# A change to a kernel

A Trainium2 kernel in Tile. Each change is traced through the code before it is run; then its result is given, and at the end why.

## The inputs

From the reference program:

~~~python
kernel_name = 'mk_macaron_d2_jaxref_r8_4ce686'
~~~

The reference program's inputs, by name, type and shape:

~~~text
L0_attn_x: float32 [16, 512, 128]
L0_attn_Wq_down: float32 [128, 1024]
L0_attn_Wk_down: float32 [128, 1024]
L0_attn_Wv_down: float32 [128, 1024]
L0_attn_Wq_up_c: float32 [64, 4]
L0_attn_Wq_up_e: float32 [64, 4]
L0_attn_Wk_up_c: float32 [64, 4]
L0_attn_Wk_up_e: float32 [64, 4]
L0_attn_Wv_up: float32 [64, 8]
L0_attn_Wc: float32 [128, 128]
L0_ffn_gamma_light: float32 [128]
L0_ffn_wq_light: float32 [128, 512]
L0_ffn_wkv_light: float32 [128, 1024]
L0_ffn_wo_light: float32 [512, 128]
L0_ffn_q_routing_token: float32 [128]
L0_ffn_kv_routing_token: float32 [128]
L0_ffn_gamma_heavy: float32 [128]
L0_ffn_wq_heavy: float32 [128, 512]
L0_ffn_wkv_heavy: float32 [1024, 128]
L0_ffn_wo_heavy: float32 [512, 128]
L1_attn_in_proj_weight: float32 [384, 128]
L1_attn_in_proj_bias: float32 [384]
L1_attn_logit_scale: float32 [16, 1, 1]
L1_attn_head_scale: float32 [16, 1, 1]
L1_attn_out_w: float32 [128, 128]
L1_attn_out_b: float32 [128]
L1_ffn_router_weight: float32 [64, 128]
L1_ffn_expert_bias: float32 [64]
L1_ffn_w1: float32 [64, 128, 64]
L1_ffn_w2: float32 [64, 64, 128]
L1_ffn_sw1: float32 [256, 128]
L1_ffn_sw2: float32 [128, 256]
~~~

## The kernel

This version passes the check below. Parts that the changes do not touch are left out, as marked.

~~~python
import math
from contextlib import ExitStack, contextmanager
import concourse.bass as bass
import concourse.tile as tile
from concourse.ap import dram_disjoint_views
from concourse import mybir
from concourse.masks import make_identity
from concourse._compat import with_exitstack
F32 = mybir.dt.float32
FR = mybir.dt.float32r
BF = mybir.dt.bfloat16
I32 = mybir.dt.int32
# ... lines 13 to 16 left out
AX = mybir.AxisListType
PSUM = bass.MemoryType.PSUM
DRAM = bass.MemoryType.DRAM
ET = mybir.EngineType
# ... lines 21 to 26 stand in the diff
T = 512
NW = T // P
D = 128
EPS = 1e-5
def spread(lists, shares=None):
    shares = shares or [1.0] * len(lists)
    todo = sorted(((k + 0.5) / len(l) * shares[i], i, k) for i, l in enumerate(lists) for k in range(len(l)))
    for _, i, k in todo:
        lists[i][k]()
class Kern:
    def __init__(self, tc, ctx, A, out, stop=6):
# ... lines 38 to 41 left out
        self.dram = ctx.enter_context(tc.tile_pool(name="dram", bufs=1, space=DRAM))
# ... lines 43 to 45 left out
    def ordered(self, *engines):
        traced = self.nc.cur_bb.bb.instructions
        last = traced[-1]
        yield
        traced = self.nc.cur_bb.bb.instructions
        start = next(k for k in reversed(range(len(traced))) if traced[k] is last) + 1
# ... lines 52 to 61 left out
    def psum(self, tag, bufs, shape=(P, 512), dt=F32):
        self.n += 1
        return self.ps.tile(list(shape), dt, tag=tag, name=f"{tag}_{self.n}", bufs=bufs)
    def t(self, pool, shape, dt, tag, bufs=None):
        self.n += 1
        return pool.tile(list(shape), dt, tag=tag, name=f"{tag}_{self.n}", bufs=bufs)
# ... lines 68 to 75 left out
    def setup(self):
        nc, tc, A = self.nc, self.tc, self.A
        c = self.const
        self.ident = c.tile([P, P], F32, name="ident")
        make_identity(nc, self.ident)
        nc.scalar.preload_act_table_set("natural_log_exp_and_others")
        self.x = []
        for b in range(NB):
# ... lines 84 to 86 left out
            self.x.append(xb)
    def stats(self, bs, rms, ws=range(NW)):
        nc = self.nc
        tiles = [(b, w) for b in bs for w in ws]
        n = len(tiles)
        st = self.t(self.sm, [P, n, 6], F32, f"st{n}", 2)
        mv = self.t(self.sm, [P, n, 2], F32, f"mv{n}")
        for i, (b, w) in enumerate(tiles):
# ... lines 95 to 97 left out
        v = self.t(self.sm, [P, k, n], F32, f"v{k}{n}")
        y = self.t(self.sm, [P, k, n], F32, f"y{k}{n}")
        z = self.t(self.sm, [P, k, n], F32, f"z{k}{n}")
        nc.vector.tensor_scalar(v[:, 0, :], mv[:, :, 1], EPS, None, op0=ALU.add)
        if rms:
            u = self.t(self.sm, [P, n], F32, f"u{n}")
            nc.vector.reciprocal(u, v[:, 0, :])
            nc.vector.tensor_mul(u, u, mv[:, :, 1])
            nc.vector.tensor_scalar(v[:, 1, :], u, 1e-24 / D, 2.0 ** 40, op0=ALU.max, op1=ALU.mult)
# ... lines 107 to 110 left out
        nc.vector.tensor_scalar(z, z, -0.5, 1.5, op0=ALU.mult, op1=ALU.add)
        nc.vector.tensor_mul(y, y, z)
        mean, rstd = mv[:, :, 0], y[:, 0, :]
        if not rms:
            return mean, rstd, None
        cs = self.t(self.sm, [P, n], F32, f"cs{n}")
        nc.vector.scalar_tensor_tensor(cs, rstd, 2.0 ** 20, y[:, 1, :], op0=ALU.mult, op1=ALU.mult)
        su = self.t(self.sm, [P, n], F32, f"su{n}")
        nc.vector.scalar_tensor_tensor(su, v[:, 1, :], 2.0 ** -20, y[:, 1, :], op0=ALU.mult, op1=ALU.mult)
        return mean, cs, su
    def ffn_weights(self):
        nc, tc, A, c = self.nc, self.tc, self.A, self.const
        self.W = {}
        with tc.tile_pool(name="wprep", bufs=2, reuse_waits="tile") as wp:
            for kind in ("light", "heavy"):
# ... lines 126 to 137 left out
                for g in range(2):
                    pq = self.psum("s", 2, (64, 512))
# ... lines 140 to 151 left out
                else:
# ... lines 153 to 156 left out
                    for g in range(2):
                        pv = self.psum("s", 2)
# ... lines 159 to 167 left out
                for g in range(2):
                    pm = self.psum("s", 2)
# ... lines 170 to 208 left out
    def ffn_front(self, st, b):
        nc = self.nc
        L = {}
        def norm():
            mean, cs, su = self.stats([b], True)
            L["xh"] = xh = self.t(self.pool, [P, NW, D], F32, "pr", 4)
            for w in range(NW):
                nc.vector.tensor_scalar(xh[:, w, :], self.x[b][:, w, :], mean[:, w:w + 1], cs[:, w:w + 1], op0=ALU.subtract, op1=ALU.mult)
            nc.sync.dma_start(st["xd"][b * T:(b + 1) * T, :].rearrange("(w p) d -> p w d", p=P), xh)
            for r in range(2):
                nc.vector.tensor_copy(st["su"][:, r, b * NW:(b + 1) * NW], su)
        def turn():
            pt = self.psum("tr", 2)
            for w in range(NW):
                nc.tensor.transpose(pt[:, w * P:(w + 1) * P], L["xh"][:, w, :], self.ident)
            L["xT"] = self.t(self.pool, [P, T], F32, "pT", 3)
            nc.scalar.copy(L["xT"], pt)
# ... lines 226 to 233 left out
    def route(self, st):
# ... lines 235 to 237 left out
        bank = self.psum("sm", 1)
        steps = []
        def begin():
            nc.tensor.transpose(bank[:, 0:P], st["su"].rearrange("p r t -> p (r t)"), self.ident)
            R["s"] = self.t(p, [P, P], F32, "rt_s", 1)
            nc.vector.tensor_mul(R["s"], st["s"], bank[:, 0:P])
            R["mx"] = self.t(p, [P, 1], F32, "rt_mx", 1)
            nc.vector.tensor_reduce(R["mx"], R["s"], axis=AX.X, op=ALU.max)
        def begin2():
            pm = bank[0:1, P:2 * P]
# ... lines 248 to 277 left out
        def keys():
            key = self.t(p, [P, P], F32, "rt_key", 1)
# ... lines 280 to 315 left out
        steps = [begin, begin2, begin3]
# ... lines 317 to 321 left out
    def soft(self, U, nh, nk, tag):
# ... lines 323 to 326 left out
        sm = self.t(self.sm, [P, nh], F32, f"{tag}sm")
# ... lines 328 to 337 left out
    def turn(self, pr):
        nc = self.nc
        pt = self.psum("tr", 2)
        for i in range(4):
            nc.tensor.transpose(pt[:, i * P:(i + 1) * P], pr[:, i * P:(i + 1) * P], self.ident)
        pT = self.t(self.pool, [P, 512], F32, "pT", 3)
        nc.vector.tensor_copy(pT, pt)
        return pT
    def pf(self):
        return self.psum("pj", 2, (P, D))
    def light(self, st, b):
        nc = self.nc
        W = self.W["light"]
        L = {}
        def begin():
            xh = self.t(self.pool, [P, NW, D], F32, "xhat2", 2)
            nc.sync.dma_start(xh, st["xd"][b * T:(b + 1) * T, :].rearrange("(w p) d -> p w d", p=P))
            pt = self.psum("tr", 2)
            for w in range(NW):
                nc.tensor.transpose(pt[:, w * P:(w + 1) * P], xh[:, w, :], self.ident)
            L["xT"] = (self.t(self.pool, [P, T], FR, "xTh", 2), self.t(self.pool, [P, T], FR, "xTl", 2))
            self.split(L["xT"][0], L["xT"][1], pt)
            L["v"] = {}
        def proj_v(w):
            tw = slice(w * P, (w + 1) * P)
            pv = self.psum("pj", 2)
# ... lines 364 to 366 left out
        def proj_t(g, h):
            if h == 0:
                L["t", g] = (self.t(self.pool, [P, 4, T], FR, "th", 2), self.t(self.pool, [P, 4, T], FR, "tl", 2))
            pj = self.psum("pj", 2)
# ... lines 371 to 377 left out
        def unit(g, w):
# ... lines 379 to 385 left out
            def turn():
                U["pT"] = self.turn(U["p"])
            def av():
# ... lines 389 to 398 left out
                    nc.vector.tensor_copy(L["at"][:, w - 1:w + 1, 2 * g:2 * g + 2, :], po)
            def out():
                if g == 0 or w % 2 == 0:
                    return
                for w1 in (w - 1, w):
                    pf = self.pf()
                    for c in range(4):
                        nc.tensor.matmul(pf, L["at"][:, w1, c, :], W["wo"][:, c, :], start=(c == 0), stop=(c == 3))
# ... lines 407 to 409 left out
    def heavy(self, st, b):
        nc = self.nc
        W = self.W["heavy"]
        L = {}
        def begin():
            loc, gix, sel = st["routed"]
            xg = self.t(self.pool, [P, 3, D], F32, "xg", 3)
            for i, col in enumerate((gix[:, 0, b:b + 1], gix[:, 0, 16 + b:17 + b], gix[:, 1, 16 + b:17 + b])):
                nc.gpsimd.indirect_dma_start(xg[:, i, :], None, st["xd"], bass.IndirectOffsetOnAxis(col, axis=0))
            L["xg"] = xg
            L["oh"] = self.t(self.pool, [P, T], F32, "xhat2", 2)
            nc.vector.tensor_scalar(L["oh"], self.iota, loc[:, b:b + 1], None, op0=ALU.is_equal)
# ... lines 422 to 431 left out
        def proj_v(j):
            pv = self.psum("pj", 2)
# ... lines 434 to 436 left out
        def proj_t(g):
            pj = self.psum("pj", 2)
# ... lines 439 to 449 left out
        def unit(g):
# ... lines 451 to 455 left out
            def turn():
                U["pT"] = self.turn(U["p"])
            def av():
                if g == 0:
                    L["po"] = self.psum("o", 1)
                for j in range(2):
                    for e in range(2):
                        h = 2 * g + e
                        nc.tensor.matmul(L["po"][64 * e:64 * e + 64, g * P:(g + 1) * P], L["v"][j][:, h * 64:(h + 1) * 64],
                                         U["pT"][:, (2 * e + j) * P:(2 * e + j + 1) * P], start=(j == 0), stop=(j == 1))
                if g == 3:
                    L["at"] = self.t(self.pool, [P, 512], F32, "at", 1)
                    nc.vector.tensor_copy(L["at"], L["po"])
            def out():
# ... lines 470 to 472 left out
                pf = self.pf()
                for c in range(4):
                    nc.tensor.matmul(pf, L["at"][:, c * P:(c + 1) * P], W["wo"][:, c, :], start=(c == 0), stop=(c == 3))
# ... lines 476 to 478 left out
            def add():
# ... lines 480 to 488 left out
    def pipeline(self, parts):
# ... lines 490 to 493 left out
        steps = []
# ... lines 495 to 499 left out
    def ffn(self, tag, gated=False):
        nc, tc = self.nc, self.tc
        with tc.tile_pool(name=f"ffn{tag}", bufs=1, reuse_waits="tile") as self.pool, tc.tile_pool(name=f"ffns{tag}", bufs=3, reuse_waits="tile") as self.sm, self.banks(f"ffn{tag}"):
# ... lines 503 to 564 left out
    def attn(self):
# ... lines 566 to 568 left out
        with tc.tile_pool(name="attn", bufs=1, reuse_waits="tile") as p, tc.tile_pool(name="attns", bufs=3, reuse_waits="tile") as self.sm, self.banks("attn"):
# ... lines 570 to 586 left out
            S = {}
            def front(b):
                L = {}
                def norm():
                    mean, rstd, _ = self.stats([b], False)
                    L["xn"] = self.t(p, [P, NW, D], F32, "xn", 1)
                    for w in range(NW):
                        nc.vector.tensor_scalar(L["xn"][:, w, :], self.x[b][:, w, :], mean[:, w:w + 1], rstd[:, w:w + 1], op0=ALU.subtract, op1=ALU.mult)
                def turn():
                    pt = self.psum("pj", 2)
                    for w in range(NW):
                        nc.tensor.transpose(pt[:, w * P:(w + 1) * P], L["xn"][:, w, :], self.ident)
                    L["x"] = (self.t(p, [P, T], FR, "axh", 1), self.t(p, [P, T], FR, "axl", 1))
                    self.split(L["x"][0], L["x"][1], pt)
                    L["f"] = self.t(p, [P, 2, T], F32, "qk", 1)
                def project(i, m):
                    pa = self.psum("pj", 2)
                    self.mm3(pa, self.AW["qk"[i], m], L["x"])
                    f = L["f"][:, i, :]
                    if m == 0:
                        nc.vector.tensor_mul(f, pa, self.rope[:, 0, :])
                    else:
                        r = self.t(p, [P, T], F32, "rot", 1)
                        nc.vector.tensor_mul(r, pa, self.rope[:, 1, :])
                        nc.gpsimd.tensor_add(f, f, r)
                def project_v():
                    pv = self.psum("pj", 2)
                    for w in range(NW):
                        tw = slice(w * P, (w + 1) * P)
                        self.mm3(pv[:, tw], (L["x"][0][:, tw], L["x"][1][:, tw]), self.AW["v", 0])
                    L["vs"] = self.t(p, [P, NW, NH, 8], F32, "vs", 4)
                    nc.scalar.copy(L["vs"], pv.rearrange("p (w h d) -> p w h d", w=NW, d=8))
# ... lines 619 to 634 left out
            def load(b, hf):
# ... lines 636 to 638 left out
                pq, pk = (S[b]["pd"][i].rearrange("i (d h) t -> (i d) h t", d=8)[:, hs, :].rearrange("r h t -> r (h t)") for i in range(2))
# ... lines 640 to 646 left out
                nc.gpsimd.tensor_copy(va[hf][:, :, :, 0:8], S[b]["vs"][:, :, HH * hf:HH * hf + HH, :])
            def maxima(b, hf):
# ... lines 649 to 651 left out
                steps = []
# ... lines 653 to 665 left out
                def last():
                    pm = self.psum("pj", 2, (32, P))
# ... lines 668 to 675 left out
            def values(b, hf):
# ... lines 677 to 690 left out
                def av(hg, j):
                    if j == 0:
                        o["po", hg] = self.psum("o", 1)
                    for e in range(4):
                        mm(o["po", hg][32 * e:32 * e + 32, j * P:T], V[:, j, 4 * hg + e, :], o[hg, j, e], start=(j == 0), stop=(j == NW - 1))
                def norm(hg):
                    o["yT", hg] = self.t(p, [P, T], F32, "yT", 2)
                    nc.scalar.copy(o["yT", hg], o["po", hg])
                def norm2(hg):
                    pq = self.psum("pj", 2)
                    for i in range(NW):
                        nc.tensor.transpose(pq[:, i * P:(i + 1) * P], o["yT", hg][:, i * P:(i + 1) * P], self.ident)
                    rc = self.t(p, [P, 16], F32, "rc", 2)
                    nc.vector.reciprocal(rc, pq.rearrange("p (g d) -> p g d", d=32)[:, :, 8])
# ... lines 705 to 707 left out
                    nc.vector.tensor_mul(S[b]["Y"][:, :, g0:g0 + 32].rearrange("p i (h d) -> p i h d", d=8),
                                         pq.rearrange("p (i h d) -> p i h d", i=NW, d=32)[:, :, :, 0:8],
                                         rc.rearrange("p (i h) -> p i h", i=NW).unsqueeze(3).to_broadcast([P, NW, 4, 8]))
                steps, late = [], []
                for hg in range(2):
                    for j in range(NW):
                        per = 4 // (NW - j) if j >= 2 else 1
                        steps += [lambda e0=e0, hg=hg, j=j, per=per: exps(hg, j, e0, per) for e0 in range(0, 4, per)]
                        late.append([lambda hg=hg, j=j: av(hg, j)] + ([lambda hg=hg: norm(hg)] if j == NW - 1 else []))
                        if len(late) > LAG:
                            steps += late.pop(0)
                return steps, sum(late, []) + [lambda: norm2(0)], [lambda: norm2(1)]
            def back(b):
                L = S[b]
                def turn():
                    pt = self.psum("pj", 2)
                    for i in range(NW):
                        nc.tensor.transpose(pt[:, i * P:(i + 1) * P], L["Y"][:, i, :], self.ident)
                    L["YT"] = self.t(p, [P, T], F32, "YT", 1)
                    nc.vector.tensor_copy(L["YT"], pt)
                def out():
                    pf = self.psum("pj", 2)
                    for i in range(NW):
                        mm(pf[:, i * P:(i + 1) * P], L["YT"][:, i * P:(i + 1) * P], self.wc, start=True, stop=True)
                    xv = self.x[b].rearrange("p w d -> p (w d)")
                    nc.vector.tensor_add(xv, xv, pf)
                return [turn, out]
            units = [(b, hf) for b in range(NB) for hf in range(2)]
            nu = len(units)
            with self.ordered(*ORD):
                for f in front(0):
                    f()
                for hf in range(2):
                    load(0, hf)
                load_v(0, 0)
                ms, last = maxima(0, 0)
                spread([ms + [last], front(1)])
                load(1, 0)
                ms, last = maxima(0, 1)
                spread([ms + [last], front(2)])
                tail, fr = [], []
                for k, (b, hf) in enumerate(units):
                    vs, l1, l2 = values(b, hf)
                    if k + 3 < nu:
                        load(*units[k + 3])
                    if k + 1 < nu:
                        tail.append(lambda: load_v(*units[k + 1]))
                    if hf == 0:
                        fr = front(b + 3) if b + 3 < NB else []
                    lists, shares = [vs, fr[5 * hf:5 * hf + 5], tail], [1.0, 1.0, 0.6]
                    if k + 2 < nu:
                        ms, last = maxima(*units[k + 2])
                        lists += [ms, [last]]
                        shares += [0.8, 1.8]
                    spread(lists, shares)
                    tail = l1 + l2 + (back(b) if hf == 1 else [])
                for f in tail:
                    f()
    def attn1_weights(self, p):
# ... lines 767 to 775 left out
        self.bo = p.tile([P, D], F32, name="bo")
        nc.sync.dma_start(self.bo, A["L1_attn_out_b"].rearrange("(o e) -> o e", o=1).to_broadcast([P, D]))
# ... lines 778 to 784 stand in the diff
        for k in range(2):
            nc.vector.tensor_copy(self.wiT[:, k * D:(k + 1) * D].rearrange("p (d h) -> p h d", d=8), pt[:, k, :].rearrange("p (h d) -> p h d", d=8))
            nc.vector.tensor_copy(self.bqk[:, k * D:(k + 1) * D].rearrange("p (d h) -> p h d", d=8), self.bi[:, k * D:(k + 1) * D].rearrange("p (h d) -> p h d", d=8))
        nc.vector.tensor_copy(self.wiT[:, 2 * D:], pt[:, 2, :])
        nc.vector.tensor_scalar(self.woT, pt[:, 3, :], hs, None, op0=ALU.mult)
# ... lines 790 to 794 left out
        nc.vector.tensor_scalar(self.qkf[:, 0, :], ls, 2.0 ** 20, None, op0=ALU.mult)
        nc.vector.memset(self.qkf[:, 1, :], 2.0 ** 20)
        self.identb1 = p.tile([P, P], BF, name="identb1")
        nc.vector.tensor_copy(self.identb1, self.ident)
    def attn1(self, gated=False):
        nc, tc = self.nc, self.tc
        mm = nc.tensor.matmul
        NS, CH, H = 3, 256, 16
        NC = NB * T // CH
        LEAD = 8
        with tc.tile_pool(name="attn1", bufs=1, reuse_waits="tile") as p, tc.tile_pool(name="attn1s", bufs=2, reuse_waits="tile") as self.sm, self.banks("attn1"):
            qh = [p.tile([P, H, 2, 2, 64], BF, name=f"qh{i}") for i in range(2)]
            kh = [p.tile([P, H, 2, 64], BF, name=f"kh{i}") for i in range(2)]
            kb = [p.tile([P, H, 2, 2, 64], BF, name=f"kb{i}") for i in range(NS)]
            qp = [p.tile([P, H, 2, 64], BF, name=f"qp{i}") for i in range(NS)]
            vb = [p.tile([P, 2, H, 32], F32, name=f"vb{i}") for i in range(NS)]
            tb = [p.tile([P, 4, 2, 2, 2, 64], BF, name=f"tb{i}") for i in range(2)]
            self.attn1_weights(p)
            cod = self.t(p, [P, 3, 2, 64], F32, "sq", 3)
# ... lines 814 to 830 left out
                nc.gpsimd.memset(vb[i][64:128, :, :, 24:25], 1.0)
            for i in range(2):
# ... lines 833 to 849 stand in the diff
            def front(c):
                L = {}
                steps = []
# ... lines 853 to 859 stand in the diff
                        f3 = L["f"].rearrange("p t k d h -> p (t k) d h")
# ... lines 861 to 875 stand in the diff
                    nc.vector.tensor_mul(y, y, z)
                    nc.vector.tensor_mul(y.rearrange("p (t e) -> p t e", t=2), y.rearrange("p (t e) -> p t e", t=2), self.qkf.rearrange("p k h -> p (k h)").unsqueeze(1).to_broadcast([P, 2, 32]))
                    nc.gpsimd.tensor_mul(f3, f3, y.rearrange("p (t h) -> p t h", t=4).unsqueeze(2).to_broadcast([P, 4, 8, H]))
                def parts(i):
                    f4 = L["f"].rearrange("p t k d h -> p t k (d h)")
                    L["p", i] = self.t(p, [P, 2, 2, P], BF, f"part1{i}", (3, 2)[i])
                    nc.scalar.copy(L["p", i], f4)
                    if i == 0:
                        nc.gpsimd.tensor_sub(f4, f4, L["p", 0])
                    else:
                        L["p", 2] = self.t(p, [P, 2, 2, P], BF, "part12", 2)
                        nc.gpsimd.tensor_sub(L["p", 2], f4, L["p", 1])
                def turn(i):
# ... lines 889 to 895 stand in the diff
                    blk = {0: 2, 1: 1, 2: 3}[i]
                    if i == 0:
# ... lines 898 to 903 left out
                def store():
                    pp = self.t(self.dram, [4, 2, 8, H, 2 * 64], BF, "pp", 6)
                    pb = self.t(self.dram, [4, 2, 8, H, 2 * 2 * 64], BF, "pb", 6)
# ... lines 907 to 914 stand in the diff
                nc.sync.dma_start(qh[u][r].rearrange("p h t g e -> p (h t g e)"), pb[0].rearrange("g d h e -> (g d) (h e)"))
                nc.sync.dma_start(kh[u][r].rearrange("p h t e -> p (h t e)"), pp[3].rearrange("g d h e -> (g d) (h e)"))
            def load(c):
# ... lines 918 to 921 left out
                pq = pp.rearrange("i g d h e -> (i g d) (h e)")
                pk = pb.rearrange("i g d h e -> (i g d) (h e)")
                nc.sync.dma_start(q[0:64], pq[16:48].unsqueeze(0).to_broadcast([2, 32, H * 128]))
                nc.sync.dma_start(q[64:96], pq[0:32])
                nc.sync.dma_start(k[0:32], pk[32:48].unsqueeze(0).to_broadcast([2, 16, H * 256]))
                nc.sync.dma_start(k[32:64], pk[16:32].unsqueeze(0).to_broadcast([2, 16, H * 256]))
# ... lines 928 to 934 stand in the diff
                    r = slice(64 * g, 64 * g + 64)
                    nc.vector.tensor_add(vb[u][r, :, :, 16 * g:16 * g + 8], pv[r].rearrange("p t (h d) -> p t h d", d=8),
                                         self.bi[r, 256:384].rearrange("p (h d) -> p h d", d=8).unsqueeze(1).to_broadcast([64, 2, H, 8]))
            def maxima(c):
                u, v, r = c % NS, c // 2 % 2, slice(64 * (c % 2), 64 * (c % 2) + 36)
                mx = self.t(p, [P, H, 2], F32, "mx1", 2)
                steps = []
                def step(h):
# ... lines 943 to 945 left out
                            mm(ps[:, e, t, :], qh[v][r, h + e, t].rearrange("p g e -> p (g e)"), kh[v][r, h + e, t, :], start=True, stop=True)
                    nc.vector.tensor_reduce(mx[:, h:h + 4, :], ps, axis=AX.X, op=ALU.max, negate=True)
# ... lines 948 to 961 stand in the diff
                o = {}
                steps = []
# ... lines 964 to 970 left out
                def av(q):
                    if q == 0:
                        o["po"] = self.psum("o", 1, (P, 4, 2, 64))
                    for t in range(2):
                        for e in range(4):
                            mm(o["po"][32 * e:32 * e + 32, q, t, :], vb[u][:, t, 4 * q + e, :], o[4 * q][:, e, t, :], start=True, stop=True)
                    if q == 3:
# ... lines 978 to 984 stand in the diff
                    rc = self.t(p, [P, H, 2], F32, "rc1", 2)
                    nc.vector.reciprocal(rc, p4[:, :, :, 8])
# ... lines 987 to 993 stand in the diff
                        YQ[w] = self.t(p, [P, NB, P], F32, "YQ", 1)
                    dst = YQ[w][:, :, 16 * s:16 * s + 16].rearrange("p b (t g n) -> p g t n b", t=2, g=2)
                    src = pt.rearrange("p g (t n b) -> p g t n b", t=2, b=NB)
                    for g in range(2):
                        nc.vector.tensor_copy(dst[:, g], src[:, g])
                for q in range(4):
# ... lines 1000 to 1011 stand in the diff
                        xv = self.x[b0 + i][:, w, :]
                        nc.vector.tensor_add(xv, xv, pf[:, i, :])
                return [lambda b0=b0: step(b0) for b0 in range(0, NB, 4)]
# ... lines 1015 to 1021 stand in the diff
                for k in range(5):
                    i = c + LEAD - k
                    if 0 <= i < NC:
                        if k == 0:
                            F[i] = front(i)
                        lists.append(F[i][k])
# ... lines 1028 to 1059 stand in the diff
        E = 64
        self.rwT = c.tile([P, E], F32, name="rwT")
        self.sw1T = c.tile([P, 2, P], F32, name="sw1T")
        self.sw2T = c.tile([P, 2, D], F32, name="sw2T")
        self.ebias = c.tile([P, E], F32, name="ebias")
        self.grp = c.tile([P, 16], F32, name="grp")
        self.gbase = c.tile([E, 1024], I16, name="gbase")
        self.io8 = c.tile([E, 8], F32, name="io8")
# ... lines 1068 to 1071 left out
        self.g = dict(keys=[c.tile([E, 1024], F32, name="keys")], sel=[c.tile([P, NW, 66], F32, name=f"sel{i}") for i in range(2)])
        with self.tc.tile_pool(name="mprep", bufs=1, reuse_waits="tile") as wp:
            rw = wp.tile([E, D], F32, name="rw")
# ... lines 1075 to 1079 left out
            nc.sync.dma_start(self.ebias, A["L1_ffn_expert_bias"].rearrange("(o e) -> o e", o=1).to_broadcast([P, E]))
            pt = self.psum("pj", 2, (P, 4, P))
            nc.tensor.transpose(pt[:, 0, 0:E], rw, self.ident[:E, :E])
            for k in range(2):
                nc.tensor.transpose(pt[:, 1 + k, :], s1[:, k, :], self.ident)
            nc.vector.tensor_copy(self.rwT, pt[:, 0, 0:E])
            nc.vector.tensor_copy(self.sw1T, pt[:, 1:3, :])
            pt = self.psum("pj", 2, (P, 2, P))
            for k in range(2):
                nc.tensor.transpose(pt[:, k, :], s2[:, k * P:(k + 1) * P], self.ident)
# ... lines 1090 to 1094 left out
            nc.vector.tensor_reduce(self.grp, g3, axis=AX.X, op=ALU.add)
            gi = wp.tile([E, 1024], I32, name="gi")
# ... lines 1097 to 1101 left out
            ji = wp.tile([E, 8], I32, name="ji")
# ... lines 1103 to 1113 left out
            for m in range(2):
                rt = self.dram.tile([NB * T + 1, 256], F32, name=f"rows{m}")
                nc.sync.dma_start(rt[NB * T:NB * T + 1, :], er)
                self.rows.append(rt)
                self.xTd.append(self.dram.tile([NB, P, T], F32, name=f"xTd{m}"))
        for s in self.g["sel"]:
            nc.vector.memset(s[:, :, E:E + 2], -3e38)
    def moe_clear(self):
        z = self.t(self.pool, [P, 2 * D], F32, "zero", 1)
        self.nc.gpsimd.memset(z, 0.0)
        steps = []
        for pl in self.planes:
            v = pl.rearrange("(p i r) d -> p i (r d)", p=P, r=2)
# ... lines 1127 to 1133 stand in the diff
        tiles = [(b, w) for b in bs for w in ws]
        L = {}
# ... lines 1136 to 1138 left out
        def norm():
            mean, rstd, _ = self.stats(bs, False, ws)
            nm = self.t(self.sm, [P, 4], F32, "gnm")
            nc.vector.scalar_tensor_tensor(nm, mean, -1.0, rstd, op0=ALU.mult, op1=ALU.mult)
            L["xr"] = xr = self.t(g, [P, 4, 256], F32, "xr", 2)
# ... lines 1144 to 1150 stand in the diff
            nc.scalar.copy(L["xT"], pt.rearrange("p (i t) -> p i t", i=4))
            xd = self.xTd[m]
            if len(bs) == 1:
                nc.sync.dma_start(xd[bs[0]], L["xT"].rearrange("p i t -> p (i t)"))
# ... lines 1155 to 1161 stand in the diff
            nc.scalar.activation(sc, pl, AF.Exp, scale=-1.0)
            nc.vector.tensor_scalar(sc, sc, 1.0, None, op0=ALU.add)
            nc.vector.reciprocal(sc, sc)
            nc.gpsimd.tensor_add(sb[:, :, 0:E], sc, self.ebias.unsqueeze(1).to_broadcast([P, 4, E]))
        def choose():
            t8 = self.t(g, [P, 4, 8], F32, "t8", 2)
            rp = self.t(g, [P, 4, 66], F32, "rp", 2)
            for i in range(4):
                nc.vector.max(t8[:, i, :], sb[:, i, 0:E])
# ... lines 1171 to 1174 left out
            nc.vector.tensor_tensor(mk, rp[:, :, 0:E], sb[:, :, 0:E], op=ALU.not_equal)
            if len(bs) == 1:
                nc.sync.dma_start(self.rows[m][bs[0] * T:(bs[0] + 1) * T, :].rearrange("(w p) d -> p w d", p=P), L["xr"])
# ... lines 1178 to 1184 stand in the diff
            k, gb = (v[:, 0] if len(bs) == 1 else v[:, :, 0] for v in (k, gb))
            nc.vector.scalar_tensor_tensor(k, pg, 0.0, gb, op0=ALU.is_gt, op1=ALU.mult)
            nc.vector.tensor_add(k, k, pg)
        return [norm, turn, score, choose, key]
    def select(self, p, R):
        nc = self.nc
        E = 64
        keys = self.g["keys"][0]
        kk = self.t(p, [E, 48], F32, "kk", 1)
        tok = self.t(p, [E, 48], F32, "tok48", 1)
        cand = self.t(p, [E, 48, 8], F32, "cand", 1)
# ... lines 1196 to 1200 left out
        def spell():
            ki = self.t(p, [E, 48], I32, "ki", 1)
            nc.vector.tensor_scalar(kk, kk, 256.0, None, op0=ALU.mult)
            nc.vector.tensor_copy(ki, kk)
            nc.vector.tensor_scalar(ki, ki, 255, None, op0=ALU.bitwise_and)
            bits = self.t(p, [E, 48], F32, "bits", 1)
            nc.vector.tensor_copy(bits, ki)
            nc.vector.tensor_sub(bits, kk, bits)
            nc.vector.tensor_scalar(bits, bits, 1.0 / 32.0, None, op0=ALU.mult)
            bi = self.t(p, [E, 48, 8], I32, "bi", 1)
            for j in range(8):
                nc.vector.tensor_scalar(bi[:, :, j], ki, j, 1, op0=ALU.logical_shift_right, op1=ALU.bitwise_and)
            bf = self.t(p, [E, 48, 8], F32, "bf", 1)
            nc.gpsimd.tensor_sub(cand, bits.unsqueeze(2).to_broadcast([E, 48, 8]), self.io8.unsqueeze(1).to_broadcast([E, 48, 8]))
            nc.vector.tensor_copy(bf, bi)
            nc.vector.tensor_mul(cand, cand, bf)
        def place():
            px = self.psum("sm", 1, (48, E))
            nc.tensor.transpose(px, tok, self.ident[:E, :E])
            tT = self.t(p, [48, E], F32, "tT", 1)
            nc.vector.tensor_scalar(tT, px, -1.0, float(NB * T), op0=ALU.mult, op1=ALU.add)
            pf = self.psum("sm", 1, (P, 8, 3))
            for i, ks in enumerate(((0, 1, 2), (2, 3, 4, 5), (5, 6, 7))):
                for k in ks:
                    o = P - (48 * k - P * i)
                    nc.tensor.matmul(pf[:, :, i], self.shift[:, o:o + P], tT.rearrange("j (g k) -> j k g", k=8)[:, k, :], start=(k == ks[0]), stop=(k == ks[-1]))
            R["tf"] = self.t(p, [P, 24], F32, "tf", 1)
            nc.vector.tensor_copy(R["tf"], pf.rearrange("p g i -> p (g i)"))
# ... lines 1229 to 1232 left out
    def moe(self, m, gated):
        nc, tc = self.nc, self.tc
        E = 64
        mm = nc.tensor.matmul
        rows, planes = self.rows[m], self.planes[m]
        with tc.tile_pool(name=f"moe{m}", bufs=1, reuse_waits="tile") as p, tc.tile_pool(name=f"moes{m}", bufs=4, reuse_waits="tile") as self.sm, self.banks(f"moe{m}"):
            w1 = p.tile([P, E, 64], F32, name="w1")
# ... lines 1240 to 1247 left out
            with self.ordered(*ORD):
                if not gated:
                    gs = [self.gate(m, [b], range(NW)) for b in range(NB)]
                    for _, b, k in sorted((3 * b + k, b, k) for b in range(NB) for k in range(5)):
                        gs[b][k]()
# ... lines 1253 to 1257 left out
                V = [dram_disjoint_views(planes[:], 24) for _ in range(2)]
                U = {}
                done = []
                def gather(g):
                    for i in range(3 * g, 3 * g + 3):
                        nc.gpsimd.indirect_dma_start(G[:, i, :], None, rows, bass.IndirectOffsetOnAxis(R["tix"][:, i:i + 1], axis=0))
                def place(g):
                    s = slice(3 * g, 3 * g + 3)
                    t = lambda n, sh: self.t(p, [P, 3] + sh, F32, n, 2)
                    w = t("pw", [E])
# ... lines 1268 to 1270 left out
                    nc.vector.tensor_reduce(su, w, axis=AX.X, op=ALU.add)
                    nc.vector.tensor_scalar(su, su, 1e-20, None, op0=ALU.add)
                    nc.vector.reciprocal(su, su)
                    nc.vector.tensor_mul(w8, w[:, :, 8 * g:8 * g + 8], self.own)
                    nc.vector.tensor_reduce(pr, w8, axis=AX.X, op=ALU.add)
                    nc.vector.scalar_tensor_tensor(prs[:, s], pr, 0.5, su, op0=ALU.mult, op1=ALU.mult)
                    c8 = G[:, s, 192 + 8 * g:200 + 8 * g]
                    nc.vector.tensor_mul(c8, c8, self.upto)
                    nc.vector.tensor_reduce(rk, G[:, s, 192:200 + 8 * g], axis=AX.X, op=ALU.add)
# ... lines 1280 to 1286 left out
                def turn(g):
                    pt = self.psum("tr", 2, (P, 384))
                    for i in range(3):
                        nc.tensor.transpose(pt[:, i * P:(i + 1) * P], G[:, 3 * g + i, 0:D], self.ident)
                    U[g] = self.t(p, [P, 384], F32, "xs", 2)
                    nc.vector.tensor_copy(U[g], pt)
# ... lines 1293 to 1316 left out
                def shared(b):
                    L = {}
                    def load():
                        L["x"] = self.t(p, [P, T], F32, "sxT", 3)
                        nc.sync.dma_start(L["x"], self.xTd[m][b])
# ... lines 1322 to 1366 left out
    def build(self):
# ... lines 1368 to 1372 left out
        with ExitStack() as right:
            def moe_setup():
                c = right.enter_context(tc.tile_pool(name="c1", bufs=1, reuse_waits="tile", side="right"))
                self.gp = right.enter_context(tc.tile_pool(name="gate", bufs=1, reuse_waits="tile", side="right"))
# ... lines 1377 to 1451 left out
~~~

## The check

Each version is built for the chip and then run in the instruction-level simulator with its race detector on. The run must end, and the outputs must be finite and agree with the reference within bounds. A version can fail by a data race, a semaphore race, a deadlock, NaN or inf, wrong values, a read of memory that it has not written, or a refusal by the build. The simulator fills memory that was never written with NaN and refuses most reads of bytes that still belong to an earlier tile. Tile gives a tile its slot at its first write; tiles of one tag take their slots in the order in which the code first writes them, while other ready work may be reordered; a deadlock over slots is found when the kernel is built.

## Change 1, to the kernel above

~~~diff
--- before.py
+++ after.py
@@ -21,6 +21,11 @@
 RT = 0.98
 TL = 2
 SHM = 0.8
+FP = (0.02, 0.14, 0.2, 0.5, 0.25, 0.6, 0.16, 0.42, 0.72)
+VP = (0.3, 0.18, 0.43, 0.68, 0.93, 0.05)
+EP = (0.0, 0.25, 0.45, 0.5, 0.7, 0.75, 0.95)
+TP = (0.15, 0.35, 0.7)
+LP = (0.3, 0.35)
 ORD = (ET.Activation, ET.PE)
 P = 128
 NB = 16
@@ -778,7 +783,7 @@
         self.wiT = p.tile([P, 3 * D], F32, name="wiT")
         self.woT = p.tile([P, D], F32, name="woT")
         self.bqk = p.tile([P, 2 * D], F32, name="bqk")
-        pt = self.psum("pj", 2, (P, 4, P))
+        pt = self.psum("pj", 3, (P, 4, P))
         for k in range(3):
             nc.tensor.transpose(pt[:, k, :], wr[:, k, :], self.ident)
         nc.tensor.transpose(pt[:, 3, :], wo, self.ident)
@@ -833,17 +838,25 @@
                 nc.vector.memset(tb[i], 0.0)
             XT, YQ, S = {}, {}, {}
             def prelude(w):
-                mean, rstd, _ = self.stats(range(NB), False, [w])
-                XT[w] = self.t(p, [P, P, NB], F32, "xT1", 2)
-                for b0 in range(0, NB, 4):
-                    xn = self.t(p, [P, 4, D], F32, "sq", 3)
-                    pt = self.psum("pj", 2)
+                L = {}
+                def begin():
+                    L["mean"], L["rstd"], _ = self.stats(range(NB), False, [w])
+                    XT[w] = self.t(p, [P, P, NB], F32, "xT1", 2)
+                def norm(b0):
+                    L[b0] = xn = self.t(p, [P, 4, D], F32, "sq", 3)
                     for i in range(4):
                         b = b0 + i
-                        nc.vector.tensor_scalar(xn[:, i, :], self.x[b][:, w, :], mean[:, b:b + 1], rstd[:, b:b + 1], op0=ALU.subtract, op1=ALU.mult)
-                        nc.tensor.transpose(pt[:, i * P:(i + 1) * P], xn[:, i, :], self.ident)
+                        nc.vector.tensor_scalar(xn[:, i, :], self.x[b][:, w, :], L["mean"][:, b:b + 1], L["rstd"][:, b:b + 1], op0=ALU.subtract, op1=ALU.mult)
                         nc.gpsimd.tensor_add(self.x[b][:, w, :], self.x[b][:, w, :], self.bo)
+                def turn(b0):
+                    pt = self.psum("pj", 3)
+                    for i in range(4):
+                        nc.tensor.transpose(pt[:, i * P:(i + 1) * P], L[b0][:, i, :], self.ident)
                     nc.scalar.copy(XT[w][:, :, b0:b0 + 4].rearrange("p n b -> p b n"), pt.rearrange("p (b n) -> p b n", b=4))
+                steps = [begin]
+                for b0 in range(0, NB, 4):
+                    steps += [lambda b0=b0: norm(b0), lambda b0=b0: turn(b0)]
+                return steps
             def tokens(c):
                 w, s = divmod(c, 8)
                 return XT[w][:, 16 * s:16 * s + 16, :].rearrange("p n b -> p (n b)")
@@ -853,7 +866,7 @@
                 def project(t):
                     if t == 0:
                         L["f"] = self.t(p, [P, 2, 2, 8, H], F32, "f", 5)
-                    pq = self.psum("pj", 2, (P, 256))
+                    pq = self.psum("pj", 3, (P, 256))
                     mm(pq, tokens(c)[:, t * P:(t + 1) * P], self.wiT[:, 0:256], start=True, stop=True)
                     nc.vector.tensor_add(L["f"][:, t].rearrange("p k d h -> p (k d h)"), pq, self.bqk)
                     if t == 1:
@@ -861,15 +874,16 @@
                         L["sq"] = self.t(p, [P, 4, 8, H], F32, "sq", 3)
                         nc.gpsimd.tensor_mul(L["sq"], f3, f3)
                 def norms():
-                    f3 = L["f"].rearrange("p t k d h -> p (t k) d h")
-                    sq = L["sq"]
-                    v = self.t(p, [P, 64], F32, "nv", 2)
-                    y = self.t(p, [P, 64], F32, "ny", 2)
-                    z = self.t(p, [P, 64], F32, "nz", 2)
-                    nc.vector.tensor_reduce(v.rearrange("p (t h) -> p t h", t=4), sq.rearrange("p t d h -> p t h d"), axis=AX.X, op=ALU.add)
+                    v = L["v"] = self.t(p, [P, 64], F32, "nv", 2)
+                    y = L["y"] = self.t(p, [P, 64], F32, "ny", 2)
+                    nc.vector.tensor_reduce(v.rearrange("p (t h) -> p t h", t=4), L["sq"].rearrange("p t d h -> p t h d"), axis=AX.X, op=ALU.add)
                     nc.vector.tensor_scalar(v, v, 1e-24, 2.0 ** 40, op0=ALU.max, op1=ALU.mult)
                     nc.scalar.activation(y, v, AF.Ln)
                     nc.scalar.activation(y, y, AF.Exp, scale=-0.5)
+                def norms2():
+                    f3 = L["f"].rearrange("p t k d h -> p (t k) d h")
+                    v, y = L["v"], L["y"]
+                    z = self.t(p, [P, 64], F32, "nz", 2)
                     nc.vector.tensor_mul(z, y, y)
                     nc.vector.tensor_mul(z, z, v)
                     nc.vector.tensor_scalar(z, z, -0.5, 1.5, op0=ALU.mult, op1=ALU.add)
@@ -889,7 +903,7 @@
                     if i == 0:
                         L["tp"] = self.t(p, [P, 4, 2, 2, 64], BF, "tp", 2)
                     tp, t2 = L["tp"], tb[c % 2]
-                    pt = self.psum("pj", 2, (P, 2, 2, 2, 64), BF)
+                    pt = self.psum("pj", 3, (P, 2, 2, 2, 64), BF)
                     for k in range(2):
                         for t in range(2):
                             nc.tensor.transpose(pt[:, k, :, t, :], L["p", i][:, t, k, :], self.identb1)
@@ -907,8 +921,8 @@
                     nc.sync.dma_start(pp.rearrange("i g d h e -> (d h) (i g) e"), L["tp"].rearrange("p i g t e -> p (i g) (t e)"))
                     nc.sync.dma_start(pb.rearrange("i g d h e -> (d h) (i g) e"), tb[c % 2].rearrange("p i g t a e -> p (i g) (t a e)"))
                     S[c] = (pp, pb)
-                return [[lambda: project(0), lambda: project(1)], [norms], [lambda: parts(0)], [lambda: parts(1)],
-                        [lambda: turn(0), lambda: turn(1), lambda: turn(2), store]]
+                return [[(FP[0], lambda: project(0)), (FP[1], lambda: project(1))], [(FP[2], norms), (FP[3], norms2)], [(FP[4], lambda: parts(0))], [(FP[5], lambda: parts(1))],
+                        [(FP[6], lambda: turn(0)), (FP[7], lambda: turn(1)), (FP[8], lambda: turn(2)), (FP[8], store)]]
             def load_max(c):
                 u, r = c // 2 % 2, slice(64 * (c % 2), 64 * (c % 2) + 16)
                 pp, pb = S[c]
@@ -928,7 +942,7 @@
                 nc.sync.dma_start(k[64:96], pk[32:64])
             def project_v(c):
                 u = c % NS
-                pv = self.psum("pj", 2, (P, 2, P))
+                pv = self.psum("pj", 3, (P, 2, P))
                 for t in range(2):
                     mm(pv[:, t, :], tokens(c)[:, t * P:(t + 1) * P], self.wiT[:, 256:384], start=True, stop=True)
                 for g in range(2):
@@ -948,14 +962,13 @@
                 for h in range(0, H, 4):
                     steps.append(lambda h=h: step(h))
                 def last():
-                    pm = self.psum("sm", 1, (32, P))
+                    pm = self.psum("pj", 3, (32, P))
                     nc.tensor.transpose(pm, mx.rearrange("p h t -> p (h t)"), self.ident)
                     mh = self.t(p, [32, P], BF, "mh1", 2)
                     nc.vector.tensor_copy(mh, pm)
                     for g in range(2):
                         nc.sync.dma_start(qp[u][100 + g:101 + g].rearrange("o h t e -> o (h t) e"), mh[:, 64 * g:64 * g + 64])
-                steps.append(last)
-                return steps
+                return steps, last
             def values(c):
                 w, s = divmod(c, 8)
                 u = c % NS
@@ -978,7 +991,7 @@
                         o["yT"] = self.t(p, [P, 4, P], F32, "yT1", 1)
                         nc.scalar.copy(o["yT"], o["po"].rearrange("p q t e -> p q (t e)"))
                 def norm():
-                    pq = self.psum("pj", 2, (P, 4, P))
+                    pq = self.psum("pj", 3, (P, 4, P))
                     for q in range(4):
                         nc.tensor.transpose(pq[:, q, :], o["yT"][:, q, :], self.ident)
                     p4 = pq.rearrange("p q (e g x) -> p (q e) g x", e=4, g=2)
@@ -987,7 +1000,7 @@
                     o["Y"] = self.t(p, [P, 2, D], F32, "Y1", 2)
                     nc.vector.tensor_mul(o["Y"].rearrange("p g (h d) -> p h g d", d=8), p4[:, :, :, 0:8], rc.unsqueeze(3).to_broadcast([P, H, 2, 8]))
                 def turn():
-                    pt = self.psum("pj", 2, (P, 2, P))
+                    pt = self.psum("pj", 3, (P, 2, P))
                     for g in range(2):
                         nc.tensor.transpose(pt[:, g, :], o["Y"][:, g, :], self.ident)
                     if s == 0:
@@ -1000,12 +1013,11 @@
                     steps.append(lambda q=q: exps(4 * q))
                     if q:
                         steps.append(lambda q=q: av(q - 1))
-                steps.append(lambda: av(3))
-                return steps, [norm, turn]
+                return steps, [lambda: av(3), norm, turn]
             def back(w):
                 steps = []
                 def step(b0):
-                    pf = self.psum("pj", 2, (P, 4, D))
+                    pf = self.psum("pj", 3, (P, 4, D))
                     for i in range(4):
                         mm(pf[:, i, :], YQ[w][:, b0 + i, :], self.woT, start=True, stop=True)
                     for i in range(4):
@@ -1015,7 +1027,7 @@
             F = {}
             gates = []
             def choices(w):
-                gs = [self.gate(1, range(b0, b0 + 4), [w]) for b0 in range(0, NB, 4)]
+                gs = [self.gate(1, range(b0, b0 + 4), [w], ("pj", 3)) for b0 in range(0, NB, 4)]
                 return [gs[j][k] for _, j, k in sorted((3 * j + k, j, k) for j in range(4) for k in range(5))]
             def fronts(c):
                 lists = []
@@ -1028,32 +1040,37 @@
                 return lists
             with self.ordered(*ORD):
                 nc.scalar.preload_act_table_set("natural_log_exp_and_others")
-                prelude(0)
-                tail = []
+                for f in prelude(0):
+                    f()
+                tail, more = [], []
                 for c in range(-LEAD, NC):
-                    lists = fronts(c)
+                    todo = [x for l in fronts(c) for x in l] + tail
+                    tail = []
                     if 0 <= c + 3 < NC:
-                        load_max(c + 3)
+                        todo.append((LP[0], lambda: load_max(c + 3)))
                     if 0 <= c + 2 < NC:
-                        load(c + 2)
-                        lists.append([lambda: project_v(c + 2)] + maxima(c + 2))
-                    nx = []
+                        todo.append((LP[1], lambda: load(c + 2)))
+                        ms, last = maxima(c + 2)
+                        todo += [(VP[0], lambda: project_v(c + 2))] + list(zip(VP[1:5], ms))
+                        tail.append((VP[5], last))
                     if c >= 0:
-                        vs, nx = values(c)
-                        lists.append(vs)
-                    lists.append(tail)
-                    if c >= 0 and gates:
-                        lists.append(gates[:3])
-                        gates = gates[3:]
-                    spread(lists)
-                    tail = nx
-                    if gated and c >= 0 and c % 8 == 0 and c:
-                        gates = choices(c // 8 - 1)
-                    if c >= 0 and c % 8 == 7:
-                        tail = nx + back(c // 8)
-                    if c % 8 == 5 and 0 <= c + 11 < NC:
-                        prelude((c + 11) // 8)
-                for f in tail + (choices(NW - 1) if gated else []):
+                        vs, late = values(c)
+                        todo += zip(EP, vs)
+                        tail += zip(TP, late)
+                    if c % 8 == 6 and 0 <= c + 10 < NC:
+                        more += prelude((c + 10) // 8)
+                    if gated and c >= 9 and c % 8 == 1:
+                        more += choices(c // 8 - 1)
+                    if c >= 8 and c % 8 == 0:
+                        todo += zip((0.75, 0.8, 0.85, 0.9), back(c // 8 - 1))
+                    n = 5 if c % 8 >= 6 else 4
+                    todo += [((k + 0.4) / n, f) for k, f in enumerate(more[:n])]
+                    more = more[n:]
+                    for _, f in sorted(todo, key=lambda x: x[0]):
+                        f()
+                for _, f in tail:
+                    f()
+                for f in back(NW - 1) + (choices(NW - 1) if gated else []):
                     f()
     def moe_weights(self, c):
         nc, A = self.nc, self.A
@@ -1127,7 +1144,7 @@
             for i in range(0, 108, 9):
                 steps.append(lambda v=v, i=i: self.nc.sync.dma_start(v[:, i:i + 9, :], z.unsqueeze(1).to_broadcast([P, 9, 2 * D])))
         return steps
-    def gate(self, m, bs, ws):
+    def gate(self, m, bs, ws, bank=("sm", 1)):
         nc, g = self.nc, self.gp
         E = 64
         mm = nc.tensor.matmul
@@ -1144,7 +1161,7 @@
             for i, (b, w) in enumerate(tiles):
                 nc.scalar.activation(xr[:, i, 0:D], self.x[b][:, w, :], AF.Identity, scale=rstd[:, i:i + 1], bias=nm[:, i:i + 1])
         def turn():
-            pt = self.psum("sm", 1)
+            pt = self.psum(*bank)
             for i in range(4):
                 nc.tensor.transpose(pt[:, i * P:(i + 1) * P], L["xr"][:, i, 0:D], self.ident)
             L["xT"] = self.t(g, [P, 4, P], F32, "gxT", 1)
@@ -1155,7 +1172,7 @@
             else:
                 nc.sync.dma_start(xd[bs[0]:bs[-1] + 1, :, ws[0] * P:(ws[0] + 1) * P].rearrange("b p t -> p b t"), L["xT"])
         def score():
-            pl = self.psum("sm", 1, (P, 4, E))
+            pl = self.psum(*bank, (P, 4, E))
             for i in range(4):
                 mm(pl[:, i, :], L["xT"][:, i, :], self.rwT, start=True, stop=True)
             sc = L["xr"][:, :, 128:192]
@@ -1178,7 +1195,7 @@
             else:
                 nc.sync.dma_start(self.rows[m][0:NB * T].rearrange("(b w p) d -> w p b d", p=P, w=NW)[ws[0], :, bs[0]:bs[-1] + 1, :], L["xr"])
         def key():
-            pg = self.psum("sm", 1, (E, 4, 16))
+            pg = self.psum(*bank, (E, 4, 16))
             for i in range(4):
                 mm(pg[:, i, :], L["xr"][:, i, 192:256], self.grp, start=True, stop=True)
             k, gb = (v.rearrange("e (b w g) -> e b w g", b=NB, w=NW)[:, bs[0]:bs[-1] + 1, ws[0]:ws[-1] + 1, :] for v in (keys, self.gbase))
~~~

### Trace

1. Hunks in diff order.
- Constants FP, VP, EP, TP, LP: sort keys.
- `attn1_weights`, `project`, `turn`, `project_v`, `norm`, `values.turn`, `back`: PSUM tag "pj" bufs 2 to 3.
- `prelude` becomes steps begin, norm(b0), turn(b0), using tags "xT1" (2), "sq" (3), "pj".
- `norms` splits into `norms` and `norms2` ("nv", "ny", "nz", 2 each).
- `last`: PSUM "sm" becomes "pj"; it is returned separately and moves to the next trip at 0.05.
- `av(3)` moves to the tail: reads vb[u], writes "o" (1) and "yT1" (1).
- `choices` and `gate` take the bank ("pj", 3).
- The main loop sorts by key; `prelude` and `choices` are drained through `more`; `back` moves.

2. PSUM. "pj" gains one bank; "sm" leaves `last` and the gate's three tiles. Any remaining "sm" use in `attn1` would sit in lines left out. If none remains, the bank total is unchanged. Each "pj" tile is written and read within one step, so three slots cannot lock on their own.

3. Order of one trip c, by key, ties in list order: 0.0 exps0(c); 0.02 project0; 0.05 last(c+2); 0.14 project1(c+8); 0.15 av3(c-1); 0.16 turn0(c+4); 0.18 max step0; 0.2 norms(c+7); 0.25 parts0(c+6), exps1; 0.3 load_max(c+3), project_v(c+2); 0.35 norm(c-1), load(c+2); 0.42 turn1; 0.43 max; 0.45 av0(c); 0.5 norms2, exps2; 0.6 parts1(c+5); 0.7 turn(c-1), av1; 0.72 turn2, store(c+4); 0.75 exps3, back; 0.95 av2. One correction: `last` appended in trip c-1 belongs to chunk c+1. EP has seven keys for seven steps: exps0, exps1, av0, exps2, av1, exps3, av2.

4. Is vb overwritten before av(3)? av3(c-1) reads `vb[(c-1)%3]` at 0.15. project_v(c+2) writes `vb[(c+2)%3]`, the same buffer, at 0.3. The read is traced first, so the write waits behind it. `L["po"]`-style "o" tile: av3(c-1) copies it out at 0.15 and av0(c) takes the slot at 0.45. yT is written at 0.15, read by norm at 0.35, rewritten a trip later.

5. The exp tiles. exps3(c-1) is read by av3 at 0.15 of trip c, after exps0(c) at 0.0 takes another tile: two are live, and exps1 follows at 0.25. Between exps0 and av0 the pair exps0, exps1 is live, as the old order required. The bufs count is in lines 964 to 970, left out; two slots suffice for the printed order.

6. qp and kb. load(c+2) at 0.35 writes buffer (c+2)%3, last read by exps3(c-1) in the previous trip. last(c+1) at 0.05 writes rows 100 and 101 of `qp[(c+1)%3]`, after load(c+1) a trip earlier and a full trip before exps0(c+1). The final `last` is for chunk 31, appended at c=29, run at c=30; exps0(31) follows at c=31.

7. qh and kh. load_max(c+3) writes `qh[(c+3)//2%2]`, rows from 64*((c+3)%2), while maxima(c+2) reads rows from 64*(c%2). At c=0: the write is qh[1] rows 64..79, the read qh[1] rows 0..35. At c=1: qh[0] against qh[1]. Always disjoint. S[c+3] was stored at 0.72 of trip c-1. The lambdas over `c` run inside their own trip. "mx1" (2): mx(c+2) is first written at 0.18, after last(c+1) has freed its tile's reader at 0.05.

8. Tag "sq" (3). The front tile is written at 0.14 of trip c and read at 0.2 of c+1, so two are live between 0.14 and 0.2. prelude(1) is queued at c=-2 (-2%8=6, 8//8=1). With n=5 the keys are 0.08, 0.28, 0.48, 0.68, 0.88: begin, norm0, turn0, norm4, turn4; c=-1 takes norm8 0.08, turn8 0.28, norm12, turn12. At 0.14 of c=-1 the live tiles are front(6), xn8 and the new front(7): three slots, exactly full, and each reader is traced after without needing a fourth.

9. XT. XT[1] is complete at c=-1 (key 0.7 at n=5 spacing for four items: 0.68); project0(8) reads it at c=0. XT[2] is first written at c=6 with two slots; XT[0]'s last reader is project_v(7) at c=5. XT[3] at c=14 follows project_v(15) at c=13. These close.

10. The `more` queue with gates. choices(0) is queued at c=9: 20 steps at n=4 run over c=9..13, leaving the queue empty for prelude(3) at c=14 ((14+10)//8=3, 24<32). choices(1) runs c=17..21, choices(2) c=25..29, choices(3) after the loop. back(0) at c=8 keys 0.75 to 0.9 follows turn(7) at 0.7, which completes YQ[0]. turn(8) takes the single "YQ" slot at 0.7 of c=9, after back(0). The gate on column 0 starts at c=9 after back(0) has updated x. After the loop the tail runs av3, norm, turn of chunk 31 in list order, then back(3). The `stats` tiles of prelude use tags with n=16, the gate's with n=4, so they do not share slots.

11. The `self.x` update. In norm(b0) the VectorE `tensor_scalar` reads `self.x[b][:, w, :]` and the GpSimd `tensor_add` then writes it; Tile orders the pair. `begin` traces the statistics before any add of `bo` for that column.

12. Front stages. norms at 0.2 and norms2 at 0.5 run in the same trip, parts0 a trip later. "f" (5): written at trip i-8, last read by parts1 at trip i-5, four live. "part10" (3): written 0.25 of trip i-6, read by turn0 at 0.16 of i-4: two live at each new write plus it, within three. "part11" and "part12" (2): written 0.6 of i-5, read 0.42 and 0.72 of i-4; part12(i+1) is written at 0.6 before turn2(i) at 0.72, so two are live. "tp" (2) is written and stored within one trip; tb[c%2] likewise. "pp", "pb" (6) are stored at i-4, last read by load at i-2.

13. Mixed shapes on "pj": the (32, P) transpose and the gate's (E, 4, 16) outputs each start with their own first write, and every read covers only the written part: `pm` whole, `pg` whole.

14. Weighing. No printed line shows a stale read, a missing writer or a slot cycle. The riskiest access is av3(c-1) reading vb that project_v(c+2) rewrites, closed by TP[0]=0.15 preceding VP[0]=0.3; next is the exactly full "sq" tag of step 8, and the PSUM bank total depends on lines left out. The forecast is a pass.

Verdict before the run: it passes the check (chance of passing: 80 in 100).

### Result

The version passed the check.

## Why change 1 passed

A near version deadlocked:

~~~text
DeadlockException: Deadlock detected!
Tile xT1_8901_34094 (needed by I-34266, InstTensorCopy from kernel.py::850) is waiting for a slot of tag 'xT1' of pool 'attn1' (bufs=2); all of that tag's slots are held by xT1_8685_32993, xT1_8710_33129.
If the tiles on a line above must be live at the same time, raise bufs= for their tag or give some of them another tag.
  line 1459, in kernel: with tile.TileContext(nc) as tc:
~~~

From that version to this one (the hunks that bear on the fault; 5 others are left out):

~~~diff
--- before.py
+++ after.py
@@ -1039,31 +1043,33 @@
                 for f in prelude(0):
                     f()
-                tail, ahead = [], []
+                tail, more = [], []
                 for c in range(-LEAD, NC):
-                    lists = fronts(c)
+                    todo = [x for l in fronts(c) for x in l] + tail
+                    tail = []
                     if 0 <= c + 3 < NC:
-                        load_max(c + 3)
+                        todo.append((LP[0], lambda: load_max(c + 3)))
                     if 0 <= c + 2 < NC:
-                        load(c + 2)
-                        lists.append([lambda: project_v(c + 2)] + maxima(c + 2))
-                    nx = []
+                        todo.append((LP[1], lambda: load(c + 2)))
+                        ms, last = maxima(c + 2)
+                        todo += [(VP[0], lambda: project_v(c + 2))] + list(zip(VP[1:5], ms))
+                        tail.append((VP[5], last))
                     if c >= 0:
-                        vs, nx = values(c)
-                        lists.append(vs)
-                    lists.append(tail)
-                    if c % 8 == 2 and 0 <= c + 14 < NC:
-                        ahead = prelude((c + 14) // 8)
-                    lists.append(ahead[:3])
-                    ahead = ahead[3:]
-                    if c >= 0 and gates:
-                        lists.append(gates[:3])
-                        gates = gates[3:]
-                    spread(lists)
-                    tail = nx
-                    if gated and c >= 0 and c % 8 == 0 and c:
-                        gates = choices(c // 8 - 1)
-                    if c >= 0 and c % 8 == 7:
-                        tail = nx + back(c // 8)
-                for f in tail + (choices(NW - 1) if gated else []):
+                        vs, late = values(c)
+                        todo += zip(EP, vs)
+                        tail += zip(TP, late)
+                    if c % 8 == 6 and 0 <= c + 10 < NC:
+                        more += prelude((c + 10) // 8)
+                    if gated and c >= 9 and c % 8 == 1:
+                        more += choices(c // 8 - 1)
+                    if c >= 8 and c % 8 == 0:
+                        todo += zip((0.75, 0.8, 0.85, 0.9), back(c // 8 - 1))
+                    n = 5 if c % 8 >= 6 else 4
+                    todo += [((k + 0.4) / n, f) for k, f in enumerate(more[:n])]
+                    more = more[n:]
+                    for _, f in sorted(todo, key=lambda x: x[0]):
+                        f()
+                for _, f in tail:
+                    f()
+                for f in back(NW - 1) + (choices(NW - 1) if gated else []):
                     f()
     def moe_weights(self, c):
~~~

The tightest place is tag "xT1", two slots, which holds XT[w]. The rule comes from Tile's slot handling and the message: a third tile gets a slot at its first write only after all readers of an older tile are done. XT[2] needs the slot of XT[0], whose last reader is `project_v(7)`, traced at c=5 through `project_v(c + 2)`.

The near version queued the prelude with `if c % 8 == 2 and 0 <= c + 14 < NC`, three steps a trip. So `prelude(2)` began at c=2 and its first copy into XT[2] was traced there, ahead of `project_v(5)`, `project_v(6)` and `project_v(7)` at c=3 to 5, while XT[1] was still being read by `project`. The message fits: xT1_8901_34094 waits for a slot, both held by xT1_8685_32993 and xT1_8710_33129, likely XT[0] and XT[1]. The cycle likely closes through ordered TensorE work or "pj" slots queued behind the stalled copy; the message does not name it. Tile found this while building, so no program resulted.

This version uses `if c % 8 == 6 and 0 <= c + 10 < NC`: XT[2] is first written at c=6, XT[3] at c=14 after `project_v(15)` at c=13. The original kernel was safe because it called `prelude` at the end of c=5.

On a chip. No chip run of this version is shown, and a pass in the simulator leaves that open.

The trace in hindsight. Step 9 decided it. False steps: step 9, "key 0.7" for XT[1] complete: the fourth item at n=5 has key (3+0.4)/5 = 0.68, the other figure that the step gives. Step 3, "0.45 av0(c); 0.5 norms2" omits max steps at 0.68 and 0.93 but is not false; its "0.05 last(c+2)" is last(c+1), corrected in place. Step 12, "part10 ... two live at each new write plus it": turn0(i) at 0.16 precedes parts0(i+2) at 0.25, so two are live including the new one. Steps 2 and 5 rested on left-out lines; the pass settles that the banks and exp slots suffice in the build. Step 14 ranked vb riskiest, not "xT1".

To carry over. When a prelude that fills a two-slot tag is moved earlier in a software pipeline, find the trip of its first write and check that the last reader of the tile two back is traced before it.
